# A change to a kernel

A Trainium2 kernel in Tile for eight cores. Each change is traced through the code before it is run; then its result is given, and at the end why.

## The inputs

From the reference program:

~~~python
kernel_name = 'mk_early_fusion_d1_tok_img768_r4_eb64e7'
~~~

The reference program's inputs, by name, type and shape, before any split over the cores:

~~~text
x: bfloat16 [32, 3, 64, 64]
txt: bfloat16 [32, 128, 192]
L0_tok_ln_gamma: bfloat16 [3840]
L0_tok_ln_beta: bfloat16 [3840]
L0_tok_W: bfloat16 [3840, 192]
L0_tok_b: bfloat16 [192]
L0_attn_W_Q: bfloat16 [12, 192, 64]
L0_attn_W_K: bfloat16 [12, 192, 64]
L0_attn_W_V: bfloat16 [12, 192, 64]
L0_attn_W_O: bfloat16 [768, 192]
L0_ffn_Wr: bfloat16 [192, 8]
L0_ffn_w1: bfloat16 [8, 192, 768]
L0_ffn_b1: bfloat16 [8, 768]
L0_ffn_w2: bfloat16 [8, 768, 192]
L0_ffn_b2: bfloat16 [8, 192]
~~~

## The kernel

This version passes the check below. Parts that the changes do not touch are left out, as marked.

~~~python
import numpy as np
import concourse.bass as bass
import concourse.tile as tile
from concourse import mybir
from concourse.libnrt import get_dma_mask_from_physical, logical_to_physical_core_id
F32 = mybir.dt.float32
BF = mybir.dt.bfloat16
FH = mybir.dt.float16
U32 = mybir.dt.uint32
ALU = mybir.AluOpType
ACTF = mybir.ActivationFunctionType
AX = mybir.AxisListType
C = 192
LIM = (88, 144, 192, 192, 192)
LO = (0, 8, 24, 44, 0)
CAPACITY = 864
ZMIN, ZMAX = 1e-26, 1e26
NH = 12
ORDER = """
xp0 xp1 xe0:S xp2 xp3 xe2:V xe1:V xe3:S k5 qe5:S istm:V ke5:S k3 ist6:V ist2:V ist3:V smm5 qe3:S ist0:V ist5:V ex5:S ist1:V k1
ke3:V ist4:V cm5:G smm3 qe1:S scr:V ke1:V ex3:S k0 sm:V win0:V win2:S iv1:V bmat win3:V cm3:G win4:V win1:S wtr0 iv3:V ke0:V wtr2
wtr3 B4:S wtr4 qe0:S iv2:V wtr1 iv4:V bsel gsc0:V smm1 k4 ex1:S Bsb:V amat0 gsc1:V qe4:S cm1:G ke4:S iv5:V irm v0 irl:S amat1
ve01:S ve00:S v2 himg:V smm0 lst:V ve20:S lmv:V himh:V lrs:S ve21:V k2 ex0:S lx1:V xpi smm4 qe2:V ke2:S cm0:G xei:V ex4:S ik0 smm2
cm4:V iqe0:S ex2:S ike0:V ik1 is0 iqe1:V ike1:S cr0 ise0:S cm2:V v4 cre0:S ism0:V is1 ve40:V ise1:S cr1 ve41:V v1 ism1:V cre1:S
a1_4 ve10:S a1_0 rec4:V ve11:S at4:V v3 rec0:V a2_4 at0:V ve30:S a1_1 atT4:S ve31:V a2_0 rec1:V b1_4 at1:V atT0:S a1_2 st4:V hc4:S
mv4:V rs4:S a2_1 rec2:V nm4:V a1_3 at2:V xh4:S atT1:S c1_4 a2_2 rec3:V c1e4:V at3:V b1_0 atT2:S c2_4 b1_1 st0:V lg4:V hc0:S mv0:V
mx4:V b1_2 fill4 rs0:S wc4:G ix4:V st1:V nm0:V hc1:S mv1:V oh4:G xh0:V rs1:S ml4:G st2:V c1_0 fill3 nm1:V mv2:V xh1:V c1e0:S rs2:S c2_0 fill3 c1_1 fill3
lg0:V hc2:S nm2:V mx0:V c1e1:S wc0:G ix0:V xh2:S c2_1 fill2 lg1:V oh0:G c1_2 mx1:V a2_3 ml0:G ix1:V c1e2:V wc1:G oh1:V dp0 c2_2 atT3:S
hp0 ml1:V lg2:V mx2:V dp1 fill1 hp1 wc2:G ix2:V hpe0:S po1:V oh2:V O1_4:S O1_3:V b1_3 O1_2:V ml2:G hpe1:V O1_5:G O1_6:V dp2 O1_7:S
O1_1:V dp4 st3:V hp2 O1_0:G po4:V mv3:V po2:V O4_7:V rs3:S O4_4:G g11_1 O2_3:V O4_0:V g10_1 O2_2:S O4_5:V g21_1 nm3:V g20_1 O4_6:V
O4_1:G O4_2:V g11_4 O2_4:V xh3:S po0:V g10_4 O2_1:V O4_3:V O2_6:G hpe2:S O2_5:V c1_3 O0_1:S O2_7:V g20_4 c1e3:V g21_4 O0_2:G hc3:V
O0_0:S c2_3 g11_2 O0_3:G lg3:V g10_2 mx3:V g01_4 O0_4:S O0_6:G ix3:V g00_1 oh3:V O2_0:G g00_0 ml3:V gel:S g01_0 cps dp3 g01_1
cnt:V po3:V wc3:G g00_4 O3_2:V g00_2 O3_0:V O3_1:V O3_4:G g01_2 O3_6:S O3_7:V g20_2 O3_3:V g21_2 O3_5:V O0_5:G g00_3 g01_3 O0_7:G
xg00:S g20_3 xg01:V g11_3 xg20:S g11_0 g21_3 xg11:V g10_0 g10_3 xg21:S hp3 xg10:S hpe3:V
"""
PAIRS = 6
def input_shard_spec():
    return {}
def _consts():
    p = np.arange(128)
    b, i = p // 32, p % 32
    ident = np.eye(128)
    causal = (p[:, None] <= p[None, :]).astype(np.float64)
    strict = (p[:, None] < p[None, :]).astype(np.float64)
    imgmask = ((p[:, None] <= p[None, :]) & (b[:, None] == b[None, :])).astype(np.float64)
    ones = np.ones((128, 128))
    bgt = [np.tile((b[None, :] > k), (128, 1)) for k in range(3)]
    selK = np.zeros((128, 8, 2))
    for e in range(8):
        selK[97, e, 0] = 1
        selK[98 + e, e, 1] = 1
    iota1 = np.tile(np.arange(1, C + 1), (128, 1))
    iota640 = np.tile(np.arange(640), (128, 1))
    wm = np.ones((128, 18, 18))
    for t in range(64):
        if (t // 4) % 4 == 0:
            wm[t, 0, :] = 0
        if (t // 4) % 4 == 3:
            wm[t, 17, :] = 0
        if t % 4 == 0:
            wm[t, :, 0] = 0
        if t % 4 == 3:
            wm[t, :, 17] = 0
    chA = np.concatenate([ident, causal, wm.reshape(128, 324)], 1).astype(np.float16)
    parts = dict(imgmask=imgmask, strict=strict, ones=ones, bgt0=bgt[0], bgt1=bgt[1], bgt2=bgt[2],
                 selK=selK.reshape(128, 16), iota1=iota1, iota640=iota640)
    offs, o = {}, 0
    for k, v in parts.items():
        offs[k] = (o, o + v.shape[1])
        o += v.shape[1]
    chB = np.concatenate(list(parts.values()), 1).astype(np.float16)
    cs = np.zeros((128, 64), np.float32)
    cl = np.zeros((128, 256), np.float32)
    cl[0:128:32, 128:256] = 1
    cs[:, 0] = np.where(i < 16, 0.0, -30000.0)
    cs[:, 1] = (i < 16)
    cs[:, 2] = p
    cs[:, 3] = 128 + p % 64
    cs[:, 4] = 1e-5
    cs[:, 5] = 1
    cs[:, 8:16] = np.arange(8)
    cs[:, 16:20] = (b[:, None] == np.arange(4)[None, :])
    cs[:, 20:24] = (b[:, None] <= np.arange(4)[None, :])
    cs[:, 60] = p < 64
    cs[:, 61] = p >= 64
    w5 = np.array((5, 5, 5, 1, -1, 1, -1)) / 3840
    cs[:, 32:46] = np.repeat(w5, 2)
    cs[:, 46:60] = np.repeat(w5 * np.array((128, 128, 128, 48, 48, 48, 48)), 2)
    for t in range(5):
        cs[:, 24 + t] = 128 * t + p
    for t in range(64):
        cl[t, (t // 16) * 32 + t % 16] = 1
    bm = np.zeros((8, 4, 8, 4))
    for r in range(8):
        for j in range(4):
            for r2 in range(8):
                for j2 in range(4):
                    bm[r, j, r2, j2] = (j2 * 8 + r2) < (j * 8 + r)
    sm = np.full((128, 5, 256), -1e30, np.float32)
    for k in range(5):
        if k < 4:
            sm[:, k, 32 * k:32 * k + 16] = 0
            sm[:, k, 128:256][p[:, None] >= p[None, :]] = 0
        else:
            sm[:, 4, 0:128][(p[:, None] >= p[None, :]) & (b[:, None] == b[None, :])] = 0
    return chA, chB, offs, cs, cl, bm.reshape(8, 128).astype(np.float16), sm.reshape(128, 1280)
def kernel(tc, ins, outs):
    nc = tc.nc
    out = outs[0]
    V, S, G, T = nc.vector, nc.scalar, nc.gpsimd, nc.tensor
    ET = mybir.EngineType
    chA_np, chB_np, offs_c, cs_np, cl_np, bm_np, smask_np = _consts()
    chA_d = nc.inline_tensor(chA_np, name="chat")
    chB_d = nc.inline_tensor(chB_np, name="chbt")
    cs_d = nc.inline_tensor(cs_np, name="cst")
    cl_d = nc.inline_tensor(cl_np, name="clt")
    smask_d = nc.inline_tensor(smask_np, name="smaskt")
    bm_d = nc.inline_tensor(bm_np, name="bmt")
    buf = nc.dram_tensor("gather_buf", [32, 16, 192], BF)
    from contextlib import ExitStack
    with ExitStack() as es:
        sb = es.enter_context(tc.sbuf_pool(name="sb", bufs=1))
        wk = es.enter_context(tc.sbuf_pool(name="wk", bufs=2))
        pA = es.enter_context(tc.psum_pool(name="pA", bufs=2))
        pB = es.enter_context(tc.psum_pool(name="pB", bufs=3))
        pC = es.enter_context(tc.psum_pool(name="pC", bufs=1))
        ecm = tc.sbuf_pool(name="early", bufs=1)
        early = ecm.__enter__()
        warm = sb.tile([128, 512], BF, name="warm")
        V.memset(warm[:], 0.0)
        dmy = sb.tile([128, 1], F32, name="dmy")
        V.memset(dmy[:], 0.0)
        D = early.tile([16, 3 * 18 * 64 + 2], BF, name="D")
        V.memset(D[:, 1:3457].rearrange("p (c r w) -> p c r w", c=3, w=64)[:, :, 0:18:17, :], 0.0)
        V.memset(D[:, 0:3458:3457], 0.0)
        WA = [sb.tile([128, 12, 64], BF, name="w" + nm) for nm in ("Q", "K", "V")]
        WB = sb.tile([128, 12, 64], BF, name="wQK2")
        WB2 = sb.tile([128, 6, 64], BF, name="wV2")
        chA = sb.tile([128, 580], FH, name="chA")
        chB = sb.tile([128, chB_np.shape[1]], FH, name="chB")
        cs = sb.tile([128, 64], F32, name="cs")
        cl = early.tile([128, 256], F32, name="cl")
        gb = early.tile([128, 2, 30], BF, name="gb")
        tokb = early.tile([128, 192], BF, name="tokb")
        wr = sb.tile([96, 2, 8], BF, name="wr")
        b2b = sb.tile([128, 8, 192], BF, name="b2b")
        b2r = sb.tile([128, 4, 192], BF, name="b2r")
        w1 = sb.tile([128, 2, 8, 768], BF, name="w1")
        w2 = sb.tile([128, 8, 3, 2, 192], BF, name="w2")
        wo = sb.tile([128, 3, 2, 192], BF, name="wo")
        bm = sb.tile([128, 128], FH, name="bm")
        with tc.manual_schedule(engines={ET.SP, ET.Activation, ET.Pool}):
            pid = nc.sync.partition_id()
            pidg = nc.gpsimd.partition_id()
            txt_sb = sb.tile([128, 4, 192], BF, name="txt_sb")
            nc.sync.dma_start(out=txt_sb[:], in_=ins["txt"].rearrange("(j r) s d -> r s j d", r=8)[bass.ds(pid, 1)].rearrange("r s j d -> (r s) j d"))
            tW = early.tile([128, 2, 15, 192], BF, name="tW")
            def load_w(eng, i, nm, u):
                src = ins["L0_attn_W_" + nm].rearrange("h m k -> m h k")
                if u == 0:
                    eng.dma_start(out=WA[i][:], in_=src[0:128])
                elif i < 2:
                    eng.dma_start(out=WB[64 * i:64 * i + 64], in_=src[128:192])
                else:
                    for hf in range(2):
                        eng.dma_start(out=WB2[64 * hf:64 * hf + 64], in_=src[128:192, 6 * hf:6 * hf + 6])
            nc.scalar.dma_start(out=chA[:], in_=chA_d[:])
            S.preload_act_table_set("natural_log_exp_and_others")
            S.activation(dmy[:], dmy[:], ACTF.Exp)
            load_w(nc.scalar, 0, "Q", 0)
            nc.scalar.dma_start(out=cs[:], in_=cs_d[:])
            for j in range(4):
                xb = ins["x"].rearrange("b c h w -> b (c h w)")[bass.ds((pidg if j == 3 else pid) + 8 * j, 1), :]
                for hp0, n, rs, nr in {0: ((0, 1, 1, 17), (1, 3, 0, 18)), 3: ((3, 1, 0, 17), (0, 3, 0, 18))}.get(j, ((0, 4, 0, 18),)):
                    dst = D[4 * j + hp0:4 * j + hp0 + n, 1:1 + 3456].rearrange("p (c k) -> p c k", c=3)[:, :, rs * 64:rs * 64 + nr * 64]
                    src = bass.AP(tensor=xb.tensor, offset=xb.offset + (16 * hp0 - 1 + rs) * 64, ap=[[1024, n], [4096, 3], [1, nr * 64]])
                    (G if j == 3 else nc.sync).dma_start(out=dst, in_=src)
            for i, nm in enumerate(("L0_tok_ln_gamma", "L0_tok_ln_beta")):
                G.dma_start(out=gb[:, i, :].rearrange("p (h c) -> p h c", h=2), in_=ins[nm].rearrange("(h p c) -> p h c", h=2, p=128))
            for u in range(2):
                G.memset(w1[96:128, u].rearrange("p e h -> p (e h)").bitcast(F32), 0.0)
            load_w(nc.sync, 0, "Q", 1)
            load_w(nc.sync, 1, "K", 0)
            load_w(nc.sync, 1, "K", 1)
            Tt = early.tile([64, 3, 18, 18], BF, name="Tt")
            for wp in range(4):
                d0 = D[:]
                src = bass.AP(tensor=d0.tensor, offset=d0.offset + 16 * wp, ap=[d0.ap[0], [64, 54], [1, 18]])
                nc.sync.dma_start(out=Tt[wp:64:4].rearrange("p c r w -> p (c r) w"), in_=src)
# ... lines 190 to 211 left out
        def cbv(k):
            return chB[:, offs_c[k][0]:offs_c[k][1]]
# ... lines 214 to 223 left out
        h = sb.tile([128, 5, 192], F32, name="h")
        X1 = sb.tile([128, 5, 192], FH, name="X1")
        X2 = sb.tile([128, 5, 256], FH, name="X2")
# ... lines 227 to 229 left out
        def halves(ap):
            return ap.rearrange("p (u k) -> p u k", u=2)
        def layernorm(src, dst, tag):
            n = len(src)
            st = wk.tile([128, n, 6], F32, tag="lnst" + tag)
            mv = wk.tile([128, n, 2], F32, tag="lnmv" + tag)
            rs = wk.tile([128, n], F32, tag="lnrs" + tag)
# ... lines 237 to 245 left out
        def evac(o, i, eng=None):
            if eng is None:
                cnt_ev[0] += 1
                eng = "v" if cnt_ev[0] % 2 else "s"
            if eng == "v":
                V.tensor_copy(o, i)
            else:
                S.activation(o, i, ACTF.Copy)
        xT = sb.tile([128, 2, 5, 128], FH, name="xT")
        def xpose(src, dst, k, eng):
            m = dst.shape[0]
            ps = pB.tile([m, 2, 128], FH, tag="b")
            for u in range(2):
                T.transpose(ps[:, u], src[:, k, u, 0:m], ident)
            evac(dst[:, :, k, :], ps[:], eng)
# ... lines 261 to 263 left out
        tG = early.tile([128, 2, 15, 128], BF, name="tG")
        G.memset(tG[:].rearrange("p h c (b i) -> p (h c) b i", b=4)[:, :, :, 16:32], 0.0)
        qT = sb.tile([128, 6, 5, 128], FH, name="qT")
        kT = sb.tile([128, 6, 5, 128], FH, name="kT")
        Vt = sb.tile([128, 5, 12, 65], FH, name="Vt")
        V.memset(Vt[:, :, :, 64:65], 1.0)
        PT = sb.tile([128, 6, 2, 4, 128], BF, name="PT")
        PX = sb.tile([128, 6, 2, 128], BF, name="PX")
        PI = sb.tile([128, 6, 2, 128], BF, name="PI")
        wps0 = pA.tile([128, 2, 512], F32, tag="a")
        for i in range(17):
            T.matmul(wps0[:, 0, :], warm[:, 0:128], warm[:], start=True, stop=True)
        imp = pC.tile([128, 512], F32, tag="c")
        ftgt = [imp[:, 384:512]]
        def fill(n, first=False):
            w = ftgt[0].shape[-1]
            for _ in range(max(n, n * 384 // w)):
                T.matmul(ftgt[0], warm[:, 0:128], warm[:, 0:w], start=first and _ == 0, stop=True, skip_group_check=True)
        layernorm([txt_sb[:, k, :] for k in range(4)], [X1[:, k, :] for k in range(4)], "t")
        identb = early.tile([64, 64], BF, name="identb")
        V.tensor_copy(identb[:], ident[0:64, 0:64])
        V.tensor_copy(X2[:, :, 225:226], cs[:, 24:29].unsqueeze(2))
        EN = dict(V=V, S=S, G=G)
        ops = {}
        def op(f):
            ops[f.__name__[2:]] = f
            return f
# ... lines 291 to 293 left out
        st = early.tile([64, 7, 6], F32, name="ist")
        stv = st[:].rearrange("p a (h k) -> p (a h) k", k=3)
        sm = early.tile([64, 8], F32, name="sm")
        scr = early.tile([64, 4, 14], F32, name="scr")
        offs = [(1, 1), (1, 0), (1, 2), (0, 1), (2, 1)]
        Tw = early.tile([64, 5, 3, 16, 16], BF, name="Tw")
# ... lines 300 to 302 left out
        irs = early.tile([128, 4], F32, name="irs")
        B4 = early.tile([128, 192], F32, name="B4")
        Bsb = early.tile([128, 192], F32, name="Bsb")
        himg = sb.tile([128, 192], F32, name="himg")
        himh = sb.tile([128, 192], FH, name="himh")
        ln6 = sb.tile([128, 6, 6], F32, name="ln6")
        lnm = sb.tile([128, 6, 2], F32, name="lnm")
        lnr = sb.tile([128, 6, 2], F32, name="lnr")
        def cp(e, o, i):
            evac(o, i, e.lower())
        @op
        def o_xp(k, e):
            ps = pB.tile([128, 2, 128], F32, tag="b")
            tl["xp", k] = ps
            T.matmul(ps[:, 0], X1[:, k, 0:128], ident, start=True, stop=True, skip_group_check=True)
            for u in range(2):
                T.matmul(ps[64 * u:64 * u + 64, 1], X1[:, k, 128:192], ident, start=True, stop=True, skip_group_check=True, tile_position=(0, 64 * u))
        @op
        def o_xe(k, e):
            cp(e, xT[:, :, k, :], tl["xp", k][:])
        def o_qk(i, t):
            ps = pB.tile([128, 4, 128], F32, tag="b")
            tl["qk"[i], t] = ps
            T.matmul(ps[:], WA[i][:, 2 * t:2 * t + 2, :], xT[:, 0, 0:4, :], start=True, stop=False)
            if i == 1:
                for a in range(2):
                    pr = slice(64 * a, 64 * a + 64)
                    T.matmul(tl["qk"[a], t][:], WB[pr, 2 * t:2 * t + 2, :], xT[pr, 1, 0:4, :], start=False, stop=True)
        def o_k(t, e):
            o_qk(0, t)
            o_qk(1, t)
# ... lines 334 to 337 left out
        def o_smm(t, e):
            ps = pA.tile([128, 2, 4, 128], F32, tag="a")
            tl["smm", t] = ps
            for b in range(4):
                for p in range(2):
                    pr = slice(64 * p, 64 * p + 64)
                    T.matmul(ps[:, p, b, :], kT[pr, t, b, :], qT[pr, t, b, :], start=True, stop=True)
        ops["ex"] = lambda t, e: S.activation(PT[:, t], tl["smm", t][:], ACTF.Exp, scale=0.125)
        ops["cm"] = lambda t, e: EN[e].tensor_tensor(PT[:, t], PT[:, t], causal.unsqueeze(1).unsqueeze(1).to_broadcast([128, 2, 4, 128]), ALU.mult)
        def o_v(t, hf):
            ps = pB.tile([128, 6, 64], F32, tag="b")
            tl["v", t, hf] = ps
            T.matmul(ps[:], xT[:, 0, t, :], WA[2][:, 6 * hf:6 * hf + 6, :], start=True, stop=False)
            if hf == 1:
                for a in range(2):
                    pr = slice(64 * a, 64 * a + 64)
                    T.matmul(tl["v", t, a][:], xT[pr, 1, t, :], WB2[pr], start=False, stop=True)
        def o_vv(t, e):
            o_v(t, 0)
            o_v(t, 1)
        ops["v"] = o_vv
        ops["ve"] = lambda t, hf, e: cp(e, Vt[:, t, 6 * hf:6 * hf + 6, 0:64], tl["v", t, hf][:])
        ops["istm"] = lambda e: V.tensor_tensor(Tt[:], Tt[:], wmask.unsqueeze(1).to_broadcast([64, 3, 324]).rearrange("p c (r w) -> p c r w", r=18), ALU.mult)
        ops["ist"] = lambda i, e: V.bn_stats(st[:, i], edges[i])
        ops["scr"] = lambda e: V.scalar_tensor_tensor(scr[:, 0], stv[:, :, 1], 1.0, wc14, ALU.mult, ALU.mult, accum_out=sm[:, 0:1])
        ops["sm"] = lambda e: V.tensor_scalar(sm[:, 1:2], sm[:, 0:1], -1.0, None, ALU.mult)
        ops["iv"] = lambda i, e: (
            lambda: V.tensor_scalar(scr[:, 1], stv[:, :, 1], sm[:, 0:1], None, ALU.subtract),
            lambda: V.scalar_tensor_tensor(scr[:, 2], stv[:, :, 2], 1.0, wv14, ALU.mult, ALU.mult, accum_out=sm[:, 2:3]),
            lambda: V.tensor_tensor(scr[:, 3], scr[:, 1], wc14, ALU.mult),
            lambda: V.scalar_tensor_tensor(scr[:, 0], scr[:, 3], 1.0, scr[:, 1], ALU.mult, ALU.mult, accum_out=sm[:, 3:4]),
            lambda: V.tensor_tensor(sm[:, 4:5], sm[:, 2:3], sm[:, 3:4], ALU.add))[i - 1]()
        @op
        def o_win(s, e):
            r0, c0 = offs[s]
            src = Tt[:, :, r0:r0 + 16, c0:c0 + 16]
            if e == "S":
                S.activation(Tw[:, s], src, ACTF.Identity, bias=sm[:, 1:2])
            else:
                V.tensor_scalar(Tw[:, s], src, sm[:, 0:1], None, ALU.subtract)
        @op
        def o_wtr(s, e):
            if s == 0:
                tps = pA.tile([128, 2, 16, 64], BF, tag="a")
                tl["tps"] = tps
            for hf in range(2):
                for c in range(3):
                    T.transpose(tl["tps"][:, hf, s * 3 + c, :], Tw[:, s, c, 8 * hf:8 * hf + 8, :].rearrange("p a b -> p (a b)"), identb[:])
        @op
        def o_gsc(hf, e):
            V.tensor_tensor(tG[:, hf].rearrange("p c (b i) -> p c b i", b=4)[:, :, :, 0:16], tl["tps"][:, hf, 0:15, :].rearrange("p c (b i) -> p c b i", b=4),
                            gv[:, hf].unsqueeze(2).unsqueeze(3).to_broadcast([128, 15, 4, 16]), ALU.mult)
        @op
        def o_amat(hf, e):
            for c5 in range(15):
                T.matmul(Aps, tG[:, hf, c5, :], tW[:, hf, c5, :], start=False, stop=(hf == 1 and c5 == 14), skip_group_check=True)
        @op
        def o_bmat(e):
            Bt = pB.tile([128, 2, 192], F32, tag="b")
            tl["B"] = Bt
            for n in range(30):
                hf, c5, q = n // 15, n % 15, n % 4
                T.matmul(Bt[32 * q:32 * q + 32, 0, :], bv_[:, hf, c5:c5 + 1].to_broadcast([128, 32]), tW[:, hf, c5, :], start=(n < 4), stop=(n >= 26), skip_group_check=True, tile_position=(0, 32 * q))
        ops["B4"] = lambda e: S.activation(B4[:], tl["B"][:, 0], ACTF.Copy)
        ops["bsel"] = lambda e: T.matmul(tl["B"][:, 1], selQ, B4[:], start=True, stop=True, skip_group_check=True)
        ops["Bsb"] = lambda e: V.tensor_tensor(Bsb[:], tl["B"][:, 1], tokb[:], ALU.add)
        @op
        def o_irm(e):
            ps = pB.tile([128, 1], F32, tag="b")
            tl["E"] = ps
            T.matmul(ps[:], Esel, sm[:, 4:5], start=True, stop=True)
        @op
        def o_irl(e):
            S.activation(irs[:, 1:2], tl["E"][:], ACTF.Ln, bias=epsc)
            S.activation(irs[:, 1:2], irs[:, 1:2], ACTF.Exp, scale=-0.5)
        ops["himg"] = lambda e: V.scalar_tensor_tensor(himg[:], Aps, irs[:, 1:2], Bsb[:], ALU.mult, ALU.add)
        ops["himh"] = lambda e: V.tensor_copy(himh[:], himg[:])
        ops["lst"] = lambda e: V.bn_stats(ln6[:, 5], himg[:])
        def lnrs(b):
            S.activation(lnr[:, b, 0:1], lnm[:, b, 1:2], ACTF.Ln, bias=epsc)
            S.activation(lnr[:, b, 0:1], lnr[:, b, 0:1], ACTF.Exp, scale=-0.5)
        ops["lmv"] = lambda e: V.bn_aggr(lnm[:, 5], ln6[:, 5])
        ops["lrs"] = lambda e: lnrs(5)
        ops["lx"] = lambda i, e: V.tensor_scalar(X1[:, 4, :], himg[:], lnm[:, 5, 0:1], lnr[:, 5, 0:1], ALU.subtract, ALU.mult)
        ops["xpi"] = lambda e: ops["xp"](4, e)
        ops["xei"] = lambda e: ops["xe"](4, e)
        def o_iqk(i, g):
            ps = pB.tile([128, 3, 128], F32, tag="b")
            tl["i" + "qk"[i], g] = ps
            for k in range(3):
                t = 3 * g + k
                T.matmul(ps[:, k, :], WA[i][:, 2 * t:2 * t + 2, :], xT[:, 0, 4, :], start=(k == 0), stop=False, skip_group_check=True)
            if i == 1:
                for k in range(3):
                    t = 3 * g + k
                    for a in range(2):
                        pr = slice(64 * a, 64 * a + 64)
                        T.matmul(tl["i" + "qk"[a], g][:, k, :], WB[pr, 2 * t:2 * t + 2, :], xT[pr, 1, 4, :], start=False, stop=(k == 2), skip_group_check=True)
        def o_ik(g, e):
            o_iqk(0, g)
            o_iqk(1, g)
# ... lines 439 to 442 left out
        def o_is(g, e):
            ps = pA.tile([128, 2, 4, 128], F32, tag="a")
            tl["is", g] = ps
            for i in range(3):
                t = 3 * g + i
                for p in range(2):
                    pr = slice(64 * p, 64 * p + 64)
                    T.matmul(ps[:, p, i, :], kT[pr, t, 4, :], qT[pr, t, 4, :], start=True, stop=True)
# ... lines 451 to 453 left out
        def o_cr(g, e):
            ps = pA.tile([128, 2, 4, 128], F32, tag="a")
            tl["cr", g] = ps
            for i in range(3):
                t = 3 * g + i
                for p in range(2):
                    pr = slice(64 * p, 64 * p + 64)
                    for b in range(4):
                        T.matmul(ps[32 * b:32 * b + 32, p, i, :], kT[pr, t, 4, 32 * b:32 * b + 32], qT[pr, t, b, :], start=True, stop=True)
        ops["cre"] = lambda g, e: S.activation(PX[:, 3 * g:3 * g + 3].rearrange("p t u q -> p u t q"), tl["cr", g][:, :, 0:3, :], ACTF.Exp, scale=0.125, bias=padbias)
        zr = sb.tile([128, 5, 12], F32, name="zr")
        attnT = sb.tile([128, 6, 5, 128], FH, name="attnT")
        x2T = sb.tile([96, 2, 5, 128], FH, name="x2T")
        mx = sb.tile([128, 5, 8], F32, name="mx")
        ix = sb.tile([128, 5, 8], U32, name="ix")
        oh1 = sb.tile([128, 5, 8], F32, name="oh1")
        mall = sb.tile([128, 5, 8], FH, name="mall")
        msel = sb.tile([128, 2, 4, 8], FH, name="msel")
        posm = sb.tile([128, 5, 8], F32, name="posm")
        O = sb.tile([128, 5, 8, C], FH, name="O")
        def obuild(t, es_, eng):
            for e in es_:
                lo, w = LO[t], LIM[t]
                if eng is S:
                    d2 = wk.tile([128, C], F32, tag="d2")
                    S.activation(d2[:, lo:w], iota1[:, lo:w], ACTF.Square, scale=-1.0, bias=posm[:, t, e:e + 1])
                    S.activation(O[:, t, e, lo:w], d2[:, lo:w], ACTF.Relu, scale=-1.0, bias=cs[:, 5:6])
                else:
                    eng.tensor_scalar(O[:, t, e, lo:w], iota1[:, lo:w], posm[:, t, e:e + 1], None, ALU.is_equal)
        lg = sb.tile([128, 5, 8], F32, name="lg")
        lg2 = sb.tile([128, 5, 8], F32, name="lg2")
        hsum = sb.tile([128, 5], F32, name="hsum")
        ats, ops_, avs = {}, {}, {}
        @op
        def o_a1_(b, e):
            ps = pA.tile([128, 2, 512], F32, tag="a")
            for hd in range(NH):
                o = ps[:, hd // 6, (hd % 6) * 65:(hd % 6) * 65 + 65]
                l = PT[:, hd // 2, hd % 2, b, :] if b < 4 else PI[:, hd // 2, hd % 2, :]
                T.matmul(o, l, Vt[:, b, hd, :], start=(hd % 6 == 0), stop=(b == 4), skip_group_check=True)
            if b < 4:
                for hd in range(NH):
                    o = ps[:, hd // 6, (hd % 6) * 65:(hd % 6) * 65 + 65]
                    pr = slice(32 * b, 32 * b + 32)
                    T.matmul(o, PX[pr, hd // 2, hd % 2, :], Vt[pr, 4, hd, :], start=False, stop=True, skip_group_check=True, tile_position=(32 * b, 0))
            avs[b] = ps[:, :, 0:390].rearrange("p u (k c) -> p u k c", c=65)
        def zv(b):
            return zr[:, b, :].rearrange("p (u k) -> p u k", u=2)
        ops["rec"] = lambda b, e: V.reciprocal(zv(b), avs[b][:, :, :, 64])
        @op
        def o_at(b, e):
            at = wk.tile([128, 2, 6, 64], FH, tag="at")
            V.tensor_tensor(at[:], avs[b][:, :, :, 0:64], zv(b).unsqueeze(3).to_broadcast([128, 2, 6, 64]), ALU.mult)
            ats[b] = at
        @op
        def o_a2_(b, e):
            tp = pB.tile([128, 6, 128], FH, tag="b")
            tl["tp", b] = tp
            atv = ats[b][:].rearrange("p u k c -> p (u k c)").rearrange("p (t m k) -> p t k m", t=3, k=2)
            for t in range(6):
                T.transpose(tp[:, t, :], atv[:, t // 2, t % 2, :], ident)
        ops["atT"] = lambda b, e: cp(e, attnT[:, :, b, :], tl["tp", b][:])
        @op
        def o_b1_(b, e):
            op = pB.tile([128, 192], F32, tag="b")
            T.matmul(op[:], ident, (txt_sb[:, b, :] if b < 4 else himh[:]), start=True, stop=False)
            for t in range(6):
                T.matmul(op[:], attnT[:, t, b, :], wo[:, t // 2, t % 2, :], start=False, stop=(t == 5))
            ops_[b] = op
        ops["st"] = lambda b, e: V.bn_stats(ln6[:, b], ops_[b][:])
        ops["mv"] = lambda b, e: V.bn_aggr(lnm[:, b], ln6[:, b])
        ops["rs"] = lambda b, e: lnrs(b)
        ops["nm"] = lambda b, e: V.scalar_tensor_tensor(lnr[:, b, 1:2], lnm[:, b, 0:1], -1.0, lnr[:, b, 0:1], ALU.mult, ALU.mult)
        @op
        def o_xh(b, e):
            if e == "S":
                S.activation(X2v[:, b, :, 0:96], halves(ops_[b][:]), ACTF.Identity, scale=lnr[:, b, 0:1], bias=lnr[:, b, 1:2])
            else:
                V.tensor_scalar(X2v[:, b, :, 0:96], halves(ops_[b][:]), lnr[:, b, 0:1], lnr[:, b, 1:2], ALU.mult, ALU.add)
        ops["hc"] = lambda b, e: cp(e, h[:, b, :], ops_[b][:])
        @op
        def o_c1_(b, e):
            ps = pB.tile([96, 2, 128], FH, tag="b")
            tl["c1", b] = ps
            for u in range(2):
                T.transpose(ps[:, u], X2v[:, b, u, 0:96], ident)
        ops["c1e"] = lambda b, e: cp(e, x2T[:, :, b, :], tl["c1", b][:])
        @op
        def o_c2_(b, e):
            if b == 4:
                rq = pC.tile([128, 512], F32, tag="c")
                tl["rp"] = rq[:, 0:80].rearrange("p (a b e) -> p a b e", a=2, b=5)
                if e is not None:
                    ftgt[0] = rq[:, 128:512]
            lp = tl["rp"][:, 0, b, :]
            T.matmul(lp, x2T[:, 0, b, :], wr[:, 0, :], start=(b == 4), stop=False, skip_group_check=True)
            T.matmul(lp, x2T[:, 1, b, :], wr[:, 1, :], start=False, stop=True, skip_group_check=True)
        ops["lg"] = lambda b, e: V.tensor_copy(lg[:, b, :], tl["rp"][:, 0, b, :])
        ops["mx"] = lambda b, e: V.max(mx[:, b, :], lg[:, b, :])
        ops["ix"] = lambda b, e: V.max_index(ix[:, b, :], mx[:, b, :], lg[:, b, :])
        ops["oh"] = lambda b, e: V.tensor_scalar(oh1[:, b, :], iota8, ix[:, b, 0:1], None, ALU.is_equal)
        @op
        def o_ml(b, e):
            V.scalar_tensor_tensor(mall[:, b, :], iota8, ix[:, b, 1:2], oh1[:, b, :], ALU.is_equal, ALU.add)
            if b == 4:
                V.tensor_scalar(mall[:, 4, :], mall[:, 4, :], valid, None, ALU.mult)
                for k, sel in ((0, le4), (1, sel4)):
                    V.tensor_tensor(msel[:, k], mall[:, 4, :].unsqueeze(1).to_broadcast([128, 4, 8]), sel.unsqueeze(2).to_broadcast([128, 4, 8]), ALU.mult)
        @op
        def o_dp(b, e):
            pps = tl["rp"][:, 1, b, :]
            T.matmul(pps, strict, mall[:, b, :], start=False, stop=False, skip_group_check=True)
            if b == 4:
                for b1_ in range(3):
                    T.matmul(pps, bgt[b1_], mall[:, b1_, :], start=False, stop=(b1_ == 2), skip_group_check=True)
            else:
                for b1_ in range(b):
                    T.matmul(pps, onesb, mall[:, b1_, :], start=False, stop=False, skip_group_check=True)
                T.matmul(pps, onesb, msel[:, 0, b, :], start=False, stop=True, skip_group_check=True)
        ops["po"] = lambda b, e: V.scalar_tensor_tensor(posm[:, b, :], tl["rp"][:, 1, b, :], 1.0, mall[:, b, :], ALU.add, ALU.mult)
        def wcols(t0, t1):
            n = t1 - t0
            G.tensor_tensor(hsum[:, t0:t1], mx[:, t0:t1, 0], mx[:, t0:t1, 1], ALU.add)
            G.tensor_tensor(lg2[:, t0:t1], lg[:, t0:t1], lg[:, t0:t1], ALU.add)
            G.tensor_tensor(X2[:, t0:t1, 226:234], lg2[:, t0:t1], hsum[:, t0:t1].unsqueeze(2).to_broadcast([128, n, 8]), ALU.subtract)
        ops["wc"] = lambda b, e: wcols(b, b + 1)
        ops["O"] = lambda t, x, e: obuild(t, (x,), EN[e])
        def gtile(pool, tag, nb):
            g = pool.tile([128, nb, 512], F32, tag=tag)
            return [g[:, i, :] for i in range(nb)]
        gps, gst = {}, set()
        gbk = {}
        @op
        def o_galloc(gi, d):
            if (gi, d) not in gps:
                bks = gtile(pA, "a", 2) if gi else gtile(pB, "b", 1)
                for d_ in (range(2) if gi else (d,)):
                    gbk[gi, d_] = bks[d_ if gi else 0]
                    gps[gi, d_] = bks[d_ if gi else 0].rearrange("p (e c) -> p e c", c=(128 if gi < 2 else 64))
        @op
        def o_g(gi, d, t, last):
            ops["galloc"](gi, d)
            es, lo, hi = (slice(4 * gi, 4 * gi + 4), LO[t], min(LIM[t], 128)) if gi < 2 else (slice(0, 8), 128, LIM[t])
            b0 = 0 if gi < 2 else 128
            T.matmul(gps[gi, d][:, :, lo - b0:hi - b0], X2v[:, t, d, :], O[:, t, es, lo:hi], start=(gi, d) not in gst, stop=last, skip_group_check=True)
            gst.add((gi, d))
        ops["gel"] = lambda e: S.preload_act_table(ACTF.Gelu)
        cnt = sb.tile([128, 32], FH, name="cnt")
        call = sb.tile([1, 8, 32], FH, name="call")
        def allgather(dst, src, stream=None):
            with tc.collective(replica_groups=[list(range(8))], shared_outs=[dst], sems=1, stream=stream) as cc:
                (recv,) = cc.sems
                inc = cc.remote_dma_broadcast_einops(dst, src, remote_sem=recv, repeat="R p f -> S p R f")
                cc.wait_inc(recv, inc, acquire=[dst])
        @op
        def o_cps(e):
            cps = pB.tile([128, 32], F32, tag="b")
            tl["cps"] = cps
            T.matmul(cps[:], onesb, mall[:, 0:4, :].rearrange("p b e -> p (b e)"), start=True, stop=False)
            T.matmul(cps[:], onesb, msel[:, 1].rearrange("p b e -> p (b e)"), start=False, stop=True)
        def o_cnt(e, stream=None):
            V.tensor_copy(cnt[:], tl["cps"][:])
            allgather(call[:], cnt[0:1], stream)
        ops["cnt"] = o_cnt
        perm = sb.tile([128, 640], FH, name="perm")
        permh = sb.tile([128, 128], F32, name="permh")
        hperm = PT[:].rearrange("p t u b q -> p (t u b q)")[:, 2560:4096].bitcast(F32).rearrange("p (b d) -> p b d", b=4)
        def permute():
            G.tensor_copy(permh[:].rearrange("p (j q) -> p j q", j=4), ident.rearrange("p (q j) -> p j q", j=4))
            G.tensor_copy(perm[:, 0:512].rearrange("p (b j q) -> p b j q", b=4, j=4), iota640[:, 0:512].rearrange("p (b q j) -> p b j q", b=4, j=4))
            G.tensor_copy(perm[:, 512:640], iota640[:, 512:640])
        @op
        def o_hp(b, e):
            ps = pB.tile([128, 192], F32, tag="b")
            tl["hp", b] = ps
            T.matmul(ps[:], permh[:], h[:, b, :], start=True, stop=True)
        ops["hpe"] = lambda b, e: cp(e, hperm[:, b], tl["hp", b][:])
        late = None
        fill(1, True)
        fill(3)
        toks = ORDER.split()
        lastg = {tk[1:3]: tk for tk in toks if tk[0] == "g" and tk[1].isdigit()}
        for tk in toks:
            nm_, _, e = tk.partition(":")
            if nm_ == "wc4":
                permute()
            if nm_.startswith("fill"):
                new = (1, 0) not in gps
                ops["galloc"](1, 0)
                for i in range(int(nm_[4:])):
                    T.matmul(gbk[1, 0][:, 0:384], warm[:, 0:128], warm[:, 0:384], start=new and i == 0, stop=True, skip_group_check=True)
            elif nm_[0] == "g" and nm_[1].isdigit():
                ops["g"](int(nm_[1]), int(nm_[2]), int(nm_[4]), lastg[nm_[1:3]] == tk)
            elif nm_.startswith("xg"):
                if late is None:
                    ecm.__exit__(None, None, None)
                    late = es.enter_context(tc.sbuf_pool(name="late", bufs=1, reuse_waits="tile"))
                    Xg = late.tile([128, 2, 8, C], FH, name="Xg")
                gi, d = int(nm_[2]), int(nm_[3])
                cp(e, (Xg[:, d, 4 * gi:4 * gi + 4, 0:128] if gi < 2 else Xg[:, d, :, 128:C]), gps[gi, d])
            elif nm_ in ops:
                ops[nm_](e)
            elif nm_[0] == "O":
                ops["O"](int(nm_[1]), int(nm_[3]), e)
            elif nm_[:-2] == "ve":
                ops[nm_[:-2]](int(nm_[-2]), int(nm_[-1]), e)
            else:
                ops[nm_[:-1]](int(nm_[-1]), e)
        zok = sb.tile([128, 60], F32, name="zok")
        flg = sb.tile([128, 4], F32, name="flg")
        zf = zr[:].rearrange("p t h -> p (t h)")
        def each(b, names):
            for x in names.split():
                nm_, _, e = x.partition(":")
                ops[nm_](b, e or None)
        def exchange_counts(stream=None):
            ops["cps"](None)
            ops["cnt"](None, stream)
        hid = late.tile([128, 8, 6, C], FH, name="hid")
        Y = late.tile([128, 12, 192], FH, name="Y")
        OT = O[:].rearrange("p t e c -> p (t e c)").rearrange("p (x k) -> p x k", x=12)
        offx = sb.tile([1, 4, 8, 32], FH, name="offx")
        off = sb.tile([1, 4, 8], F32, name="off")
        o2 = sb.tile([1, 4, 8], F32, name="o2")
        nk1 = sb.tile([1, 8], F32, name="nk1")
        nkh = sb.tile([1, 8], FH, name="nkh")
        nk = sb.tile([128, 8], F32, name="nk")
        flf = sb.tile([128, 2], FH, name="flf")
        flh = sb.tile([1, 2], F32, name="flh")
        flall = sb.tile([1, 8, 2], F32, name="flall")
        fli = sb.tile([1, 1], mybir.dt.int32, name="fli")
        nkr = sb.tile([128, 4, 3], F32, name="nkr")
        wkp = sb.tile([128, 12], F32, name="wkp")
        wsg = sb.tile([128, 12], F32, name="wsg")
        wsl = sb.tile([128, 24], F32, name="wsl")
        vio = sb.tile([128, 13, 8], F32, name="vio")
        hidf = hid[:].rearrange("p e t c -> p (e t) c")
        def ffn1(k):
            n = 2 if k < 2 else 4
            u0 = 2 * k if k < 2 else 4 * k - 4
            if n == 2:
                ps = pB.tile([128, 1, 2, C], F32, tag="b")
                pv = ps[:]
            else:
                pa = pA.tile([128, 2, 512], F32, tag="a")
                pv = pa[:, :, 0:2 * C].rearrange("p u (k c) -> p u k c", c=C)
            for i in range(n):
                e, ht = (u0 + i) // 6, (u0 + i) % 6
                hs = bass.ds((ht // 2) * 256 + ht % 2, 128, 2)
                for d in range(2):
                    T.matmul(pv[:, i // 2, i % 2], w1[:, d, e, hs], Xg[:, d, e, :], start=(d == 0), stop=(d == 1))
            S.activation(hidf[:, u0:u0 + n].rearrange("p (u k) c -> p u k c", k=2), pv, ACTF.Gelu)
        def slot_info():
            wps = pB.tile([128, 24], F32, tag="b")
            for e in range(8):
                T.matmul(wps[:, 2 * e:2 * e + 2], Xg[:, 1, e, 0:128], selK[:, e, :], start=(e == 0), stop=False, skip_group_check=True)
            for e in range(8):
                q = 64 * (e % 2)
                T.matmul(wps[q:q + 64, 16 + 2 * (e // 2):18 + 2 * (e // 2)], Xg[:, 1, e, 128:192], selK[:, e, :], start=False, stop=(e == 7), skip_group_check=True, tile_position=(0, q))
            V.tensor_copy(wsl[:], wps[:])
            V.tensor_copy(wsg[:], wsl[:, 1:24:2])
        def slot_weights(n):
            S.activation(wsg[:, 0:n], wsg[:, 0:n], ACTF.Tanh, scale=0.5)
            V.tensor_scalar(wsg[:, 0:n], wsg[:, 0:n], 0.5, 0.5, ALU.mult, ALU.add)
        def kept_counts():
            callv = call[:].rearrange("p r (j e) -> p e r j", j=4)
            for j in range(4):
                V.tensor_tensor(offx[:, j].rearrange("p e (r j) -> p e r j", r=8), callv, bm[0:1, 32 * j:32 * j + 32].rearrange("p (r j) -> p r j", r=8).unsqueeze(1).to_broadcast([1, 8, 8, 4]), ALU.mult)
            V.tensor_reduce(off[:], offx[:], AX.X, ALU.add)
            V.tensor_tensor(o2[:], off[:], cnt[0:1].rearrange("p (j e) -> p j e", j=4), ALU.add)
            V.tensor_scalar(o2[:], o2[:], float(CAPACITY), None, ALU.min)
            V.tensor_scalar(off[:], off[:], float(CAPACITY), None, ALU.min)
            V.tensor_tensor(o2[:], o2[:], off[:], ALU.subtract)
            V.tensor_reduce(nk1[:], o2[:].rearrange("p j e -> p e j"), AX.X, ALU.add)
            V.tensor_copy(nkh[:], nk1[:])
        def nk_spread():
            nkp = pB.tile([128, 8], F32, tag="b")
            T.matmul(nkp[:], onesb[0:1], nkh[:], start=True, stop=True)
            V.tensor_copy(nk[:], nkp[:])
        def ffn2(g, i):
            if i == 0:
                yp = pB.tile([128, 2, 192], F32, tag="b")
                yps[g] = yp
            e = 2 * g + i
            for ht in range(6):
                T.matmul(yps[g][:, i, :], hid[:, e, ht, 0:128], w2[:, e, ht // 2, ht % 2, :], start=(ht == 0), stop=(ht == 5))
            if i == 1:
                V.tensor_tensor(Y[:, 2 * g:2 * g + 2, :], yps[g][:], b2b[:, 2 * g:2 * g + 2, :], ALU.add)
        def scatter(xs):
            for x in xs:
                lo = 0 if x < 8 else 128
                V.tensor_scalar(OT[:, x, lo:640], perm[:, lo:640], wsl[:, 2 * x:2 * x + 1], wkp[:, x:x + 1], ALU.is_equal, ALU.mult)
        yps = {}
        for k in range(4):
            ffn1(k)
        kept_counts()
        V.tensor_scalar(zok[:], zf, ZMIN, None, ALU.is_ge)
        V.scalar_tensor_tensor(zok[:], zf, ZMAX, zok[:], ALU.is_le, ALU.mult, accum_out=flg[:, 0:1])
        V.tensor_scalar(flg[:, 1:2], flg[:, 0:1], 59.5, None, ALU.is_lt)
        ffn1(4)
        slot_info()
        ffn1(5)
        ffn2(0, 0)
        slot_weights(12)
        ffn1(6)
        nk_spread()
        V.tensor_tensor(nkr[:, :, 0:2], nk[:].rearrange("p (g e) -> p g e", e=2), half2.unsqueeze(1).to_broadcast([128, 4, 2]), ALU.mult)
        V.tensor_reduce(nkr[:, :, 2], nkr[:, :, 0:2], AX.X, ALU.add)
        V.scalar_tensor_tensor(wkp[:, 0:8], nk[:], iota_p, wsg[:, 0:8], ALU.is_gt, ALU.mult)
        V.scalar_tensor_tensor(wkp[:, 8:12], nkr[:, :, 2], iota_r, wsg[:, 8:12], ALU.is_gt, ALU.mult)
        ffn2(0, 1)
        scatter(range(4))
        ffn1(7)
        ffn2(1, 0)
        V.tensor_tensor(vio[:, 0:5], posm[:], nk[:].unsqueeze(1).to_broadcast([128, 5, 8]), ALU.is_le)
        for t in range(5):
            V.scalar_tensor_tensor(vio[:, 5 + t], posm[:, t], float(LIM[t]), vio[:, t], ALU.is_gt, ALU.mult)
            if LO[t]:
                V.scalar_tensor_tensor(vio[:, 9 + t], posm[:, t], float(LO[t]), mall[:, t], ALU.is_le, ALU.mult)
        V.tensor_reduce(flg[:, 2:3], vio[:, 5:13], AX.XY, ALU.add)
        V.scalar_tensor_tensor(flg[:, 3:4], flg[:, 2:3], 0.0, flg[:, 1:2], ALU.is_gt, ALU.add)
        V.tensor_scalar(flf[:], flg[:, 3:4].to_broadcast([128, 2]), 0.0, None, ALU.is_gt)
        ffn1(8)
        ffn2(1, 1)
        scatter(range(4, 8))
        ffn1(9)
        fps = pB.tile([128, 2], F32, tag="b")
        T.matmul(fps[:], onesb, flf[:], start=True, stop=True)
        V.tensor_copy(flh[:], fps[0:1])
        allgather(flall[:], flh[:])
        ffn1(10)
        ffn2(2, 0)
        ffn1(11)
        ffn2(2, 1)
        scatter(range(8, 12))
        ffn1(12)
        for r in range(2):
            Yr = pB.tile([128, 2, 192], F32, tag="b")
            for g in range(2):
                for ht in range(6):
# ... lines 794 to 801 left out
        fin = late.tile([128, 5, 192], BF, name="fin")
        for t in (4, 0, 1, 2, 3):
            fp = pB.tile([128, 192], F32, tag="b")
# ... lines 805 to 809 left out
        rec = late.tile([128, 8, 4, 192], BF, name="rec")
# ... lines 811 to 820 left out
                def send(dst, src, sem):
                    cc.remote_dma(dst, src, remote_sem=sem, pid=phys[0] % 8, routing_id=arm.pa.rid, dma_engine_mask=masks[me])
# ... lines 823 to 840 left out
        with tc.If(flag > 0):
            smk = PT[:].rearrange("p t u b q -> p (t u b q)")[:, 0:2560].bitcast(F32).rearrange("p (t k) -> p t k", t=5)
            nc.sync.dma_start(out=PT[:].rearrange("p t u b q -> p (t u b q)")[:, 0:2560].bitcast(F32), in_=smask_d[:])
            for b in (4, 0, 1, 2, 3):
                kb = min(b, 3)
                at = wk.tile([128, 2, 6, 64], FH, tag="at")
                for hd in range(NH):
                    pr = slice(64 * (hd % 2), 64 * (hd % 2) + 64)
                    sp = pB.tile([128, 256], F32, tag="b")
                    T.matmul(sp[:, 0:128], qT[pr, hd // 2, b, :], kT[pr, hd // 2, 4, :], start=True, stop=True)
                    T.matmul(sp[:, 128:256], qT[pr, hd // 2, b, :], kT[pr, hd // 2, kb, :], start=True, stop=True)
                    ss = wk.tile([128, 256], F32, tag="ss")
                    V.tensor_tensor(ss[:], sp[:], smk[:, b], ALU.add)
                    mz = wk.tile([128, 4], F32, tag="mz")
# ... lines 855 to 858 left out
                    pn = wk.tile([128, 256], FH, tag="pn")
                    V.tensor_scalar(pn[:], ss[:], mz[:, 3:4], None, ALU.mult)
                    tp = pB.tile([128, 2, 128], FH, tag="b")
                    for u in range(2):
                        T.transpose(tp[:, u, :], pn[:, 128 * u:128 * u + 128], ident)
                    pt = wk.tile([128, 2, 128], FH, tag="pt")
                    V.tensor_copy(pt[:], tp[:])
                    op = pB.tile([128, 64], F32, tag="b")
# ... lines 867 to 876 left out
            for blk in range(5):
                pb = wk.tile([128, 5, 8], F32, tag="pb")
# ... lines 879 to 882 left out
                for d in range(2):
                    m = 128
                    ps = pA.tile([128, 2, 512], F32, tag="a")
# ... lines 886 to 889 left out
                wp_ = pB.tile([128, 16], F32, tag="b")
# ... lines 891 to 896 left out
                for e in range(8):
                    V.tensor_scalar(OT[:, e, :], iota640, wsl[:, 2 * e:2 * e + 1], wkp[:, e:e + 1], ALU.is_equal, ALU.mult)
                    ps = pA.tile([128, 2, 512], F32, tag="a")
# ... lines 900 to 905 left out
                    yp = pB.tile([128, 192], F32, tag="b")
# ... lines 907 to 909 left out
                for t in range(5):
                    fp = pB.tile([128, 192], F32, tag="b")
# ... lines 912 to 922 left out
~~~

## The check

Each version is built for the chip and then run in the instruction-level simulator with its race detector on. The run must end, and the outputs must be finite and agree with the reference within bounds. A version can fail by a data race, a semaphore race, a deadlock, NaN or inf, wrong values, a read of memory that it has not written, or a refusal by the build. The simulator fills memory that was never written with NaN and refuses most reads of bytes that still belong to an earlier tile. Tile gives a tile its slot at its first write; tiles of one tag take their slots in the order in which the code first writes them, while other ready work may be reordered; a deadlock over slots is found when the kernel is built.

## Change 1, to the kernel above

~~~diff
--- before.py
+++ after.py
@@ -17,21 +17,21 @@
 ZMIN, ZMAX = 1e-26, 1e26
 NH = 12
 ORDER = """
-xp0 xp1 xe0:S xp2 xp3 xe2:V xe1:V xe3:S k5 qe5:S istm:V ke5:S k3 ist6:V ist2:V ist3:V smm5 qe3:S ist0:V ist5:V ex5:S ist1:V k1
-ke3:V ist4:V cm5:G smm3 qe1:S scr:V ke1:V ex3:S k0 sm:V win0:V win2:S iv1:V bmat win3:V cm3:G win4:V win1:S wtr0 iv3:V ke0:V wtr2
-wtr3 B4:S wtr4 qe0:S iv2:V wtr1 iv4:V bsel gsc0:V smm1 k4 ex1:S Bsb:V amat0 gsc1:V qe4:S cm1:G ke4:S iv5:V irm v0 irl:S amat1
-ve01:S ve00:S v2 himg:V smm0 lst:V ve20:S lmv:V himh:V lrs:S ve21:V k2 ex0:S lx1:V xpi smm4 qe2:V ke2:S cm0:G xei:V ex4:S ik0 smm2
-cm4:V iqe0:S ex2:S ike0:V ik1 is0 iqe1:V ike1:S cr0 ise0:S cm2:V v4 cre0:S ism0:V is1 ve40:V ise1:S cr1 ve41:V v1 ism1:V cre1:S
-a1_4 ve10:S a1_0 rec4:V ve11:S at4:V v3 rec0:V a2_4 at0:V ve30:S a1_1 atT4:S ve31:V a2_0 rec1:V b1_4 at1:V atT0:S a1_2 st4:V hc4:S
-mv4:V rs4:S a2_1 rec2:V nm4:V a1_3 at2:V xh4:S atT1:S c1_4 a2_2 rec3:V c1e4:V at3:V b1_0 atT2:S c2_4 b1_1 st0:V lg4:V hc0:S mv0:V
-mx4:V b1_2 fill4 rs0:S wc4:G ix4:V st1:V nm0:V hc1:S mv1:V oh4:G xh0:V rs1:S ml4:G st2:V c1_0 fill3 nm1:V mv2:V xh1:V c1e0:S rs2:S c2_0 fill3 c1_1 fill3
-lg0:V hc2:S nm2:V mx0:V c1e1:S wc0:G ix0:V xh2:S c2_1 fill2 lg1:V oh0:G c1_2 mx1:V a2_3 ml0:G ix1:V c1e2:V wc1:G oh1:V dp0 c2_2 atT3:S
-hp0 ml1:V lg2:V mx2:V dp1 fill1 hp1 wc2:G ix2:V hpe0:S po1:V oh2:V O1_4:S O1_3:V b1_3 O1_2:V ml2:G hpe1:V O1_5:G O1_6:V dp2 O1_7:S
-O1_1:V dp4 st3:V hp2 O1_0:G po4:V mv3:V po2:V O4_7:V rs3:S O4_4:G g11_1 O2_3:V O4_0:V g10_1 O2_2:S O4_5:V g21_1 nm3:V g20_1 O4_6:V
-O4_1:G O4_2:V g11_4 O2_4:V xh3:S po0:V g10_4 O2_1:V O4_3:V O2_6:G hpe2:S O2_5:V c1_3 O0_1:S O2_7:V g20_4 c1e3:V g21_4 O0_2:G hc3:V
-O0_0:S c2_3 g11_2 O0_3:G lg3:V g10_2 mx3:V g01_4 O0_4:S O0_6:G ix3:V g00_1 oh3:V O2_0:G g00_0 ml3:V gel:S g01_0 cps dp3 g01_1
-cnt:V po3:V wc3:G g00_4 O3_2:V g00_2 O3_0:V O3_1:V O3_4:G g01_2 O3_6:S O3_7:V g20_2 O3_3:V g21_2 O3_5:V O0_5:G g00_3 g01_3 O0_7:G
-xg00:S g20_3 xg01:V g11_3 xg20:S g11_0 g21_3 xg11:V g10_0 g10_3 xg21:S hp3 xg10:S hpe3:V
+xp0 xp1 xe0:S xp3 xe1:V xp2 xe3:V xe2:V k4 istm:V qe4:S ist2:V ist0:V k3 ke4:S ist3:V ist1:V ist6:V ist4:V smm4 ist5:V qe3:S
+scr:V ke3:S k1 sm:V win3:V ex4:S win0:V smm3 win4:V qe1:S wtr0 cm4:G iv2:V wtr3 ke1:S win2:V wtr4 k0 win1:V ex3:S wtr1 iv1:V
+qe0:S wtr2 iv3:V iv4:V bmat iv5:V cm3:G gsc0:V ke0:S k5 B4:S gsc1:V bsel qe5:S Bsb:V amat0 ke5:V irm k2 irl:S amat1 qe2:V ke2:S
+v0 himg:V himh:V smm2 lst:V ve00:S lmv:V lrs:S ve01:V smm1 v1 ex2:S lx1:V xpi ve11:V ve10:S cm2:G xei:V ex1:S smm5 ik0 ex5:S
+iqe0:V smm0 ex0:S cm1:G ike0:V ik1 cm5:V is0 iqe1:S ike1:V cr0 ise0:S cm0:V v4 ism0:V cre0:S is1 ve40:V cr1 ise1:S ve41:V ism1:V
+cre1:S v3 a1_4 ve30:V ve31:S rec4:V a1_0 at4:V v2 rec0:V at0:V a1_1 ve20:S ve21:S a2_4 rec1:V a1_2 atT4:S at1:V a2_0 a2_1 rec2:V
+at2:V atT0:S b1_4 b1_0 atT1:S st4:V b1_1 hc4:S mv4:V st0:V rs4:S mv0:V rs0:S hc0:V a1_3 nm4:V xh4:S st1:V nm0:V mv1:V rs1:S c1_4
+xh0:V c1_0 hc1:S rec3:V nm1:V c1e4:V c1e0:V xh1:S c2_4 at3:V c2_0 c1_1 a2_2 c1e1:S lg0:V hp0 atT2:S lg4:V mx0:V mx4:V ix0:V
+ix4:V c2_1 wc0:G oh0:V a2_3 oh4:V ml0:V hpe0:S wc4:G b1_2 lg1:V ml4:V atT3:S mx1:V hp1 wc1:G st2:V b1_3 ix1:V mv2:V oh1:V hc2:S
+rs2:S ml1:V dp1 hpe1:S nm2:V dp0 xh2:S st3:V po0:V po1:V O0_1:G hc3:S mv3:V c1_2 O1_7:V rs3:S O1_5:V O1_4:G hp2 O0_5:V c1e2:V
+nm3:V O0_3:S O1_6:V c2_2 O0_7:V O1_3:G lg2:V g11_1 xh3:S O1_0:V mx2:V ix2:V g10_1 wc2:G O1_1:V O0_2:S oh2:V c1_3 hp3 O1_2:V
+ml2:V O0_0:G c1e3:S dp2 O0_6:V g21_1 O0_4:V g20_1 hpe2:S g11_0 hpe3:S g00_0 po2:V O2_1:G O2_2:S O2_5:V O2_4:V c2_3 g00_1 lg3:V
+g01_0 O2_6:V dp4 mx3:V O2_0:G O2_7:V g10_0 ix3:V O2_3:S g01_1 po4:V oh3:V O4_5:V g11_2 ml3:V g10_2 O4_1:V O4_4:G O4_7:S cps
+O4_6:V dp3 g00_2 cnt:V O4_3:V g20_2 wc3:G O4_2:V g21_2 po3:V O3_1:S O4_0:V O3_3:V g01_2 O3_5:G g20_4 O3_0:V O3_7:V g21_4 O3_2:V
+g01_4 O3_6:V g01_3 O3_4:V gel:S g21_3 g20_3 xg01:S g00_3 xg21:V g00_4 g10_3 xg00:V xg20:S g11_3 g11_4 g10_4 xg11:S xg10:S
 """
 PAIRS = 6
 def input_shard_spec():
@@ -630,7 +630,7 @@
         ops["hpe"] = lambda b, e: cp(e, hperm[:, b], tl["hp", b][:])
         late = None
         fill(1, True)
-        fill(3)
+        fill(5)
         toks = ORDER.split()
         lastg = {tk[1:3]: tk for tk in toks if tk[0] == "g" and tk[1].isdigit()}
         for tk in toks:
~~~

### Trace

1. The diff in order.
 - Hunk 1 replaces the whole ORDER string. This changes the trace order and the engines of every op. It touches tags "a" (pA, 2 slots), "b" (pB, 3 slots), "c" (pC, 1 slot) and wk tag "at" (2 slots). It also touches Tt, scr, sm, qT, kT, PT, PX, Vt, X2, posm, O, perm and permh. All `fillN` tokens disappear, and several ops move between V, S and G.
 - Hunk 2 turns `fill(3)` into `fill(5)`, which writes the `imp` bank of pC.

2. Hunk 2 by numbers. `w` is 128, so `max(n, n * 384 // w)` gives 15 matmuls instead of 9. All write `imp[:, 384:512]`, and only the first of `fill(1, True)` has start. Could extra fills disturb Aps? That accumulation uses `start=False`. Per the Trainium skill's PSUM page, a plain matmul clears written-bits only as first_mm, over the bank; the added matmuls have no start. The only clear still precedes amat0.

3. Image statistics. The seven ist tokens (2, 0, 3, 1, 6, 4, 5) all follow istm and precede scr. The new iv order is iv2, iv1, iv3, iv4, iv5. Does iv2 need iv1? iv2 reads `stv[:, :, 2]` and writes scr[:, 2] and sm[:, 2:3]; iv1 writes scr[:, 1]. They are independent. iv3 follows iv1, iv4 follows iv3, and iv5 comes after both accumulators. All five windows now run on V and read sm[:, 0:1], written by scr. wtr0, which creates tl["tps"], precedes wtr3, 4, 1, 2, and each has its win before it.

4. Tag "b", first trips. xp0, xp1 live; xe0 frees one; xp3; xe1; xp2; xe3 and xe2 empty the tag. k4 takes two tiles, qe4 frees one, k3 takes two: three live, which fits. k1 and k0 each start from empty. bmat makes {k0, B}; ke0 leaves {B}; k5 makes three. Bsb and ke5 empty it. irm with k2 makes three, and irl frees one. v1 plus xpi makes three. No cycle appears here.

5. Tag "a", first half. smm4 is freed by ex4, then smm3 and tps share the two slots; ex3 and gsc1 free them. smm2 with smm1, is0 with cr0, is1 with cr1, and av4 with av0 each fill exactly two. Every smm follows its qe and ke, and every cm follows its ex. PI and PX are complete before a1_4 and a1_0. All of Vt[:, 4, :, 0:64] is written by ve40 and ve41 before a1_4.

6. Tag "b", middle trip. b1_4, b1_0 and b1_1 fill all three slots after atT0 and atT1. The next allocation is c1_4; hc4, st4 and xh4 have been traced by then, so b4 is free. xh0 comes before c1_0, which frees b0. c1e4, c1e0 and xh1 empty the tag. Tag "at": at1 needs at4's slot, and a2_4 precedes it; at2 needs at0's, after a2_0. c2_4 replaces `imp` in pC, whose last reader himg is long past. The slots close.

7. New neighbourhood after that: `c2_4 at3:V c2_0 c1_1 a2_2 c1e1:S lg0:V hp0 atT2:S lg4:V`. hp0 runs `T.matmul(ps[:], permh[:], h[:, b, :], start=True, stop=True)`. h[:, 0] was written by hc0. Who writes permh before this point?

8. permh is declared by `permh = sb.tile([128, 128], F32, name="permh")`. Its only printed write is `G.tensor_copy(permh[:].rearrange(...), ident...)` inside `permute()`. That function is called in the token loop under `if nm_ == "wc4"`. In the old ORDER, wc4 stands with ix4, ahead of `dp0 c2_2 atT3:S hp0`, so permute ran first. In the new ORDER, hp0 comes first, and only later `... ml0:V hpe0:S wc4:G`. The declaration comes after the early omitted stretches, and the printed run from there to the loop has no other writer.

9. Could dependency tracking move the write ahead of the read? Dependencies follow the traced order: hp0's read has no earlier write to wait on, and permute's later write would at most be ordered behind that read. A slot is assigned at first write, so permh has neither contents nor an assigned slot when hp0 reads it. hpe0 then copies this product to hperm[:, 0], also before wc4. The reordering thus exposes a read of unwritten memory; if it executed, the fill would make the product NaN. hp1, hp2 and hp3 come after wc4 and are sound. perm, written by the same function, is first read by scatter after the loop.

10. Router and dispatch. ix4 and oh4 precede ml4, and ml4 precedes dp1 and dp0, which need msel. dp4 follows ml0, ml1 and ml2. posm for t is written by po before each O of t: po0 and po1 before O0_1 and O1_7, po2 before O2_1, po4 before O4_5, po3 before O3_1. G ops on these touch SBUF only.

11. Gather. g11_1 needs O1_4 to O1_7: they are traced as 7, 5, 4, 6 before it, and wc1 comes earlier. g21_1 needs all eight O1, completed by O1_2. g00_0 follows O0_1, 3, 2, 0. g11_2 follows O2_5, 4, 6, 7 and wc2. With no fill tokens, (1, 0) is allocated by g11_1, and each (gi, d) gets one start through gst. In pB, g00 and g01 stay live with one slot left; c1_3 and hp3 are already freed, and cps takes that slot before cnt frees it.

12. Weighing. Slots, key creation and the other moved reads hold. The one fault is hp0 reading permh before permute writes it, on every schedule. Whether caught while building or at the simulator's read, the failure to expect is a read of never-written memory; a NaN in the product would only be its consequence. The forecast is G.

Verdict before the run: it reads memory that it has not written, or goes out of bounds (chance of passing: 4 in 100).

### Result

The version read memory that it had not written, or went out of bounds.

~~~text
concourse.bass_interp.WorkerFailure: Worker process crashed during simulation: 1 (exit code 1), 2 (exit code 1), 3 (exit code 1), 4 (exit code 1), 5 (exit code 1), 6 (exit code 1), 7 (exit code 1), 8 (exit code 1)
Worker 1 raised RuntimeError: Attempt to read data for sbuf tensor permh_276 (id: 73) accessed memory that's uninitialized
(The other workers' errors are in this exception's `raised`, and on stderr.)
~~~

## Trying a fix

Steps 7 to 9 found this fault: permh_276 (id 73) in worker 1's message is the permh that hp0 reads ahead of wc4, and all eight workers crashed. A repair must trace permute() before hp0; moving its trigger keeps the whole new ORDER.

~~~diff
--- before.py
+++ after.py
@@ -636,5 +636,5 @@
         for tk in toks:
             nm_, _, e = tk.partition(":")
-            if nm_ == "wc4":
+            if nm_ == "hp0":
                 permute()
             if nm_.startswith("fill"):
~~~

permute() is now traced directly before hp0, so that matmul waits for the Pool copy into permh. hp1, hp2, hp3 and the later scatter also follow it. The copies read only constants and take no PSUM slot; the new order and the engines stay. A recount of tag "b" never passes three live tiles, and tags "a" and "at" never pass two. What remains is a fault in left-out lines that the crash hid. Chance of passing: 90 in 100.

The patched version passed the check.

The run confirms that the patched version passes with the new ORDER and `fill(5)` kept; it was not run on a chip. The patch cures the fault, since the write to `permh` is now traced ahead of hp0's read. It gives up only the old place of the three Pool copies beside `wc4`. No run tested `fill(5)` alone. The trigger still hangs on another op's token, so a later reorder that puts `hp1` first would bring the fault back.

## Why change 1 failed

The deciding rule comes from the code: a side effect hung on one token must be traced before its readers, because a read has no dependency on a write traced after it. That unwritten bytes are refused is the stated check. In the original kernel `wc4:G` stood ahead of `hp0`, which protected the read.

A chip would likely be harmed (not run): nothing refuses the read there, so `hp0` multiplies by leftover SBUF bytes and `hpe0` stores the product in `hperm[:, 0]`. The later use of `hperm` is in lines left out.

The trace in hindsight. Steps 7 to 9 decided it, and they hold.

Step 1 overstates hunk 1 where it says that the engines of every op change: many ops keep theirs, such as `xe0:S` and `istm:V`.

Step 12 left open whether the build or the simulator would catch the read; the message settles it as a simulation error. Step 2 rested on `Aps`, and step 5's `PI` claim on the `ise` and `ism` lines, all left out. The patched version's pass supports the slot orders of steps 4 to 6 and 11, since it keeps that ORDER.

To carry over. When an ORDER string is rewritten, list every action hung on a particular token, such as `permute()` on `wc4`, and check that the token still precedes every reader of what that action writes.
